# Tidying pass over the two-layer GNN kernel: constants, tensor and semaphore declarations, one scratch tensor's name, and line wrapping

A Trainium2 kernel in raw Bass, reviewed for correctness before it was run.

## The reference

~~~python
import numpy as np
import jax
import jax.numpy as jnp
def _softmax(x, axis=-1):
    return jax.nn.softmax(x, axis=axis)
def _gelu(x):
    return jax.nn.gelu(x, approximate=True)
def _silu(x):
    return jax.nn.silu(x)
def _sigmoid(x):
    return jax.nn.sigmoid(x)
def _layernorm(x, axis=-1, eps=1e-05):
    m = jnp.mean(x, axis=axis, keepdims=True)
    v = jnp.var(x, axis=axis, keepdims=True)
    return (x - m) / jnp.sqrt(v + eps)
def _scatter_add(tgt, idx, src, axis=0):
    return tgt.at[idx].add(src)
def _segment_sum(src, seg, n):
    return jax.ops.segment_sum(src, seg, n)
kernel_name = 'mk_gnn_resnorm_d2_gnn_r64_6d0bc6'
def setup_inputs(seed: int=0):
    np.random.seed(seed)
    _w = jnp.asarray
    def _rec_inputs():
        import jax
        import jax.numpy as jnp
        _gk = jax.random.key(seed)
        x = -0.0002928 + 1 * jax.random.normal(jax.random.fold_in(_gk, 1), (100000, 64), jnp.float32)
        src = jax.random.randint(jax.random.fold_in(_gk, 2), (25000,), 0, 100000, jnp.int32)
        dst = jax.random.randint(jax.random.fold_in(_gk, 3), (25000,), 0, 100000, jnp.int32)
        _o = jnp.argsort(dst, stable=True)
        src = src[_o]
        dst = dst[_o]
        edge_attr_32 = 0.000189758 + 1.00013 * jax.random.normal(jax.random.fold_in(_gk, 11), (25000, 32), jnp.float32)
        edge_weight = jax.random.uniform(jax.random.fold_in(_gk, 13), (25000,), jnp.float32, 0.0, 0.999999)
        edge_weight_n2 = jax.random.uniform(jax.random.fold_in(_gk, 14), (25000,), jnp.float32, 0.0, 0.999999)
        return (x, src, dst, edge_attr_32, edge_weight, edge_weight_n2)
    x, src, dst, edge_attr_32, edge_weight, edge_weight_n2 = _rec_inputs()
    def _L0_gnn_setup():
        import jax, jax.numpy as jnp
        import numpy as np
        N, E, D_IN, D_OUT = (1024, 16384, 64, 64)
        EPS = 1e-08
        key = jax.random.key(seed)
        ks = jax.random.split(key, 8)
        h = jax.random.normal(ks[0], (N, D_IN), dtype=jnp.float32)
        edge_index = jax.random.randint(ks[1], (2, E), 0, N, dtype=jnp.int64 if jax.config.jax_enable_x64 else jnp.int32)
        adj_v = jax.random.uniform(ks[2], (E,), dtype=jnp.float32)
        deg_v = jax.random.uniform(ks[3], (E,), dtype=jnp.float32)
        W = jax.random.normal(ks[4], (D_IN, D_OUT), dtype=jnp.float32) / np.sqrt(D_IN)
        b = jax.random.normal(ks[5], (D_OUT,), dtype=jnp.float32) * 0.01
        deg_coeff = jnp.array([0.5, 0.0], dtype=jnp.float32)
        coeff_param = jnp.zeros((3,), dtype=jnp.float32)
        scale_param = 2.0 * jnp.ones((1,), dtype=jnp.float32)
        return {'h': h, 'edge_index': edge_index, 'adj_v': adj_v, 'deg_v': deg_v, 'W': W, 'b': b, 'deg_coeff': deg_coeff, 'coeff_param': coeff_param, 'scale_param': scale_param}
    _L0_gnn_all = _L0_gnn_setup()
    _L0_gnn_in = {k: v for k, v in _L0_gnn_all.items() if k in ('W', 'b', 'deg_coeff', 'coeff_param', 'scale_param')}
    del _L0_gnn_all
    def _L1_gnn_setup():
        import jax, jax.numpy as jnp
        import numpy as np
        N_NODES = 100000
        N_EDGES = 25000
        NODE_DIM = 64
        EDGE_DIM = 32
        HIDDEN = 64
        key = jax.random.key(seed)
        ks = jax.random.split(key, 12)
        def lin(k, out_d, in_d):
            bound = 1.0 / np.sqrt(in_d)
            kw, kb = jax.random.split(k)
            W = jax.random.uniform(kw, (out_d, in_d), jnp.float32, -bound, bound)
            b = jax.random.uniform(kb, (out_d,), jnp.float32, -bound, bound)
            return (W, b)
        x = jax.random.normal(ks[0], (N_NODES, NODE_DIM), jnp.float32)
        edge_index = jax.random.randint(ks[1], (2, N_EDGES), 0, N_NODES, jnp.int64)
        edge_feat = jax.random.normal(ks[2], (N_EDGES, EDGE_DIM), jnp.float32)
        We1, be1 = lin(ks[3], HIDDEN, NODE_DIM * 2 + EDGE_DIM)
        We2, be2 = lin(ks[4], HIDDEN, HIDDEN)
        Wn1, bn1 = lin(ks[5], HIDDEN, NODE_DIM + HIDDEN)
        Wn2, bn2 = lin(ks[6], HIDDEN, HIDDEN)
        return {'x': x, 'edge_index': edge_index, 'edge_feat': edge_feat, 'We1': We1, 'be1': be1, 'We2': We2, 'be2': be2, 'Wn1': Wn1, 'bn1': bn1, 'Wn2': Wn2, 'bn2': bn2}
    _L1_gnn_all = _L1_gnn_setup()
    _L1_gnn_in = {k: v for k, v in _L1_gnn_all.items() if k in ('We1', 'be1', 'We2', 'be2', 'Wn1', 'bn1', 'Wn2', 'bn2')}
    del _L1_gnn_all
    return {'x': x, 'src': src, 'dst': dst, 'edge_attr_32': edge_attr_32, 'edge_weight': edge_weight, 'edge_weight_n2': edge_weight_n2, 'L0_gnn_W': _L0_gnn_in['W'], 'L0_gnn_b': _L0_gnn_in['b'], 'L0_gnn_deg_coeff': _L0_gnn_in['deg_coeff'], 'L0_gnn_coeff_param': _L0_gnn_in['coeff_param'], 'L0_gnn_scale_param': _L0_gnn_in['scale_param'], 'L1_gnn_We1': _L1_gnn_in['We1'], 'L1_gnn_be1': _L1_gnn_in['be1'], 'L1_gnn_We2': _L1_gnn_in['We2'], 'L1_gnn_be2': _L1_gnn_in['be2'], 'L1_gnn_Wn1': _L1_gnn_in['Wn1'], 'L1_gnn_bn1': _L1_gnn_in['bn1'], 'L1_gnn_Wn2': _L1_gnn_in['Wn2'], 'L1_gnn_bn2': _L1_gnn_in['bn2']}
def reference(x, src, dst, edge_attr_32, edge_weight, edge_weight_n2, L0_gnn_W, L0_gnn_b, L0_gnn_deg_coeff, L0_gnn_coeff_param, L0_gnn_scale_param, L1_gnn_We1, L1_gnn_be1, L1_gnn_We2, L1_gnn_be2, L1_gnn_Wn1, L1_gnn_bn1, L1_gnn_Wn2, L1_gnn_bn2):
    import jax
    import jax.numpy as jnp
    def _L0_gnn_ref(h, edge_index, adj_v, deg_v, W, b, deg_coeff, coeff_param, scale_param):
        import jax, jax.numpy as jnp
        import numpy as np
        N, E, D_IN, D_OUT = (1024, 16384, 64, 64)
        EPS = 1e-08
        n_nodes = h.shape[0]
        Wh = h @ W + b
        row, col = (edge_index[0], edge_index[1])
        sc = jax.nn.softplus(deg_coeff[0] * deg_v + deg_coeff[1])
        Wr = Wh[row]
        Wc = Wh[col]
        dot = jnp.sum(Wr * Wc, axis=-1)
        nr = jnp.sqrt(jnp.sum(Wr * Wr, axis=-1))
        nc = jnp.sqrt(jnp.sum(Wc * Wc, axis=-1))
        sim = dot / jnp.maximum(nr * nc, EPS)
        sim_pos = jax.nn.relu(sim)
        sim_neg = -jax.nn.relu(-sim)
        no_diag = (row != col).astype(Wh.dtype)
        base = adj_v * sc * no_diag
        prop_pos = jax.ops.segment_sum((base * sim_pos)[:, None] * Wc, row, num_segments=n_nodes)
        prop_neg = jax.ops.segment_sum((base * sim_neg)[:, None] * Wc, row, num_segments=n_nodes)
        coeff = jax.nn.softmax(coeff_param)
        scale = jax.nn.softplus(scale_param)
        return scale * (coeff[0] * prop_pos + coeff[1] * prop_neg + coeff[2] * Wh)
    def _L1_gnn_ref(x, edge_index, edge_feat, We1, be1, We2, be2, Wn1, bn1, Wn2, bn2):
        import jax, jax.numpy as jnp
        import numpy as np
        N_NODES = 100000
        N_EDGES = 25000
        NODE_DIM = 64
        EDGE_DIM = 32
        HIDDEN = 64
        row, col = (edge_index[0], edge_index[1])
        m_input = jnp.concatenate([x[row], x[col], edge_feat], axis=-1)
        h = jax.nn.silu(m_input @ We1.T + be1)
        m_ij = jax.nn.silu(h @ We2.T + be2)
        agg = jax.ops.segment_sum(m_ij, row, num_segments=x.shape[0])
        h2 = jax.nn.silu(jnp.concatenate([x, agg], axis=-1) @ Wn1.T + bn1)
        return h2 @ Wn2.T + bn2
    edge_index = jnp.stack([src, dst])
    x = _layernorm(x + _L0_gnn_ref(x, edge_index, edge_weight, edge_weight_n2, L0_gnn_W, L0_gnn_b, L0_gnn_deg_coeff, L0_gnn_coeff_param, L0_gnn_scale_param), axis=-1)
    x = _layernorm(x + _L1_gnn_ref(x, edge_index, edge_attr_32, L1_gnn_We1, L1_gnn_be1, L1_gnn_We2, L1_gnn_be2, L1_gnn_Wn1, L1_gnn_bn1, L1_gnn_Wn2, L1_gnn_bn2), axis=-1)
    return x
_drawn_inputs = setup_inputs
def setup_inputs(seed=0):
    import zlib
    import numpy as np
    out = dict(_drawn_inputs(seed))
    spreads = {'L0_gnn_coeff_param': (0.0, 0.1)}
    factors = {'edge_attr_32': 8.0,
     'edge_weight': 5.346,
     'edge_weight_n2': 8.0,
     'L0_gnn_b': 7.852,
     'L0_gnn_deg_coeff': 8.0,
     'L1_gnn_We1': 8.0,
     'L1_gnn_be1': 41.218,
     'L1_gnn_We2': 8.0,
     'L1_gnn_be2': 64.0,
     'L1_gnn_bn1': 3.562}
    for name, (base, spread) in spreads.items():
        noise = np.random.default_rng([zlib.crc32(name.encode()), seed]).standard_normal(out[name].shape)
        drawn = base * np.exp(spread * noise) if base else spread * noise
        out[name] = jnp.asarray(drawn.astype(out[name].dtype))
    for name, factor in factors.items():
        out[name] = (out[name] * factor).astype(out[name].dtype)
    return out
~~~

## The kernel before

This version passed the check below.

Parts that the change does not touch are left out, as marked.

~~~python
import concourse.bass as bass
from concourse import mybir
from contextlib import ExitStack
F32 = mybir.dt.float32
I32 = mybir.dt.int32
BF16 = mybir.dt.bfloat16
ALU = mybir.AluOpType
ACT = mybir.ActivationFunctionType
AXX = mybir.AxisListType.X
class Chain:
    def __init__(self, eng, sem):
        self.eng, self.sem, self.n, self.passed = eng, sem, 0, 0
    def mark(self, ins):
        ins.then_inc(self.sem, 1)
        self.n += 1
        return self.n
    def need(self, n):
        self.eng.wait_ge(self.sem, self.passed + n)
        self.eng.nop(nofuse=True)
    def step(self, ins):
        self.need(self.mark(ins))
def wait(eng, sem, value):
    if isinstance(value, int) and value <= 0:
        return
    eng.wait_ge(sem, value)
    eng.nop(nofuse=True)
LAG = 5
def over_groups(eng, groups, body, chain=None, per_pass=0):
    pairs = (groups - LAG) // 2
    assert LAG + 2 * pairs == groups
    for i in range(LAG):
        body(i, i % 2, i // 2)
    n = chain.n if chain else 0
    with eng.Fori(0, pairs) as k:
        if chain:
            chain.passed = k * per_pass
        body(k * 2 + LAG, LAG % 2, k + LAG // 2)
        body(k * 2 + LAG + 1, (LAG + 1) % 2, k + (LAG + 1) // 2)
    if chain:
        assert chain.n - n == per_pass, chain.n - n
        chain.n, chain.passed = n + pairs * per_pass, 0
    for i in range(groups, groups + LAG):
        body(i, i % 2, i // 2)
def gnn(nc, x, src, dst, edge_attr, edge_w, edge_w2, W, b, deg_coeff, coeff_param, scale_param,
        We1, be1, We2, be2, Wn1, bn1, Wn2, bn2, out):
    N, F = x.shape
    E, EF = edge_attr.shape
    P = 128
    T = -(-E // P)
    G = 4
    GROUPS = T // G
    assert T == GROUPS * G
    FULL = E // T
    REST = E - FULL * T
    assert FULL == P - 1
    TRASH = N
    R = 8
    CH = P * R
    HALF = GROUPS
    B_STEP = -(-(N - CH - HALF * CH) // (HALF - 1))
    B0 = N - CH - (HALF - 1) * B_STEP
    assert B0 <= HALF * CH and B_STEP <= CH
    EPS_LN, EPS_SIM = 1e-5, 1e-8
    ZR = -(-(N + 2 * P) // (GROUPS * P)) * P
    sums = nc.dram_tensor("prop_sums", [GROUPS * ZR, F], F32, kind="Internal").ap()
    aggs = nc.dram_tensor("message_sums", [GROUPS * ZR, F], F32, kind="Internal").ap()
    src_rows = nc.dram_tensor("src_rows", [1 + T, P], F32, kind="Internal").ap()
    ctx = ExitStack()
    with ctx:
        def sb(name, shape, dt=F32):
            return ctx.enter_context(nc.sbuf_tensor(name, shape, dt))
        def ps(name):
            return ctx.enter_context(nc.psum_tensor(name, [P, 512], F32))
        def sem(name):
            return ctx.enter_context(nc.semaphore(name))
        ident = sb("ident", [P, P])
# ... lines 77 to 84 left out
        wh_w = sb("wh_w", [P, P])
        wc_w = sb("wc_w", [P, F])
        z_w = sb("z_w", [P, P])
        n2_w = sb("n2_w", [P, P])
        brow = sb("brow", [P, F])
        brow_c = sb("brow_c", [P, F])
        zrow = sb("zrow", [P, F])
        be2_row = sb("be2_row", [P, F])
        bn2_row = sb("bn2_row", [P, F])
        bn2_c = sb("bn2_c", [P, F])
        PARTS = (0, 32, 64)
        ones_b = sb("ones_b", [65, P], BF16)
        rows8 = sb("rows8", [65, 2, R, F], BF16)
        part_b = sb("part_b", [P, 2, F], BF16)
        part = sb("part", [P, 2, F])
        left = sb("left", [P, 2, F])
        rmean = sb("rmean", [P, 3])
        be1_col = sb("be1_col", [F, 1])
        bn1_col = sb("bn1_col", [P, 1])
        par = sb("par", [P, 6])
        pe_ = sb("par_e", [P, 8])
        warm = sb("warm", [1, 1])
        cs = sb("cs", [P, 3])
        src_i = sb("src_i", [P, T], I32)
        dst_i = sb("dst_i", [P, T], I32)
        src_f = sb("src_f", [P, T])
        dst_f = sb("dst_f", [P, T])
        base = sb("base", [P, T])
        ew = sb("ew", [P, T])
        ew2 = sb("ew2", [P, T])
        tmp_a = sb("tmp_a", [P, T])
        tmp_b = sb("tmp_b", [P, T])
        gat_idx = sb("gat_idx", [P, T + 2 * G, 2], I32)
        off_trash = sb("off_trash", [P, T])
        sct_idx = sb("sct_idx", [P, T], I32)
        ef = sb("ef", [P, T, EF])
        srct = sb("srct", [P, 2, P])
        y_all = sb("y_all", [P, T, 2 * F])
        stage = y_all[:, 0:9, :]
        gi = [sb(f"gi{q}", [P, G, 2], I32) for q in range(2)]
        si = [sb(f"si{q}", [P, G], I32) for q in range(2)]
# ... lines 126 to 135 left out
        whc = [sb(f"whc{q}", [P, G, F]) for q in range(2)]
        sq = sb("sq", [P, G, 2 * F])
        prod = sb("prod", [P, G, F])
        n2 = sb("n2", [P, G, 2])
        nn = sb("nn", [P, G])
        dot = [sb(f"dot{q}", [P, G]) for q in range(2)]
        sc1 = sb("sc1", [P, G])
        sc2 = sb("sc2", [P, G])
        cnt = sb("cnt", [P, G])
        cnt_x = sb("cnt_x", [P, G // 2])
        msg = sb("msg", [P, G, F])
        x1e = sb("x1e", [P, G, 2 * F])
        sm = [sb(f"sm{q}", [P, G, F]) for q in range(2)]
        NE = 2 * G
        raw = sb("raw", [P, NE + 2 * R])
        rv = sb("rv", [P, NE + 2 * R])
        ry = sb("ry", [P, NE + 2 * R])
        rw = sb("rw", [P, NE + 2 * R])
        xd = sb("xd", [P, R * F])
        xdt = sb("xdt", [P, R * F])
        x1t = sb("x1t", [P, R * F])
        sqd = sb("sqd", [P, R * F])
        sqv = sb("sqv", [P, R * F])
        x1d = [sb(f"x1d{q}", [P, R * F]) for q in range(2)]
        hd = sb("hd", [P, R * F])
        vd = [sb(f"vd{q}", [P, R * F]) for q in range(2)]
        od = sb("od", [P, R * F])
        zero = sb("zero", [P, ZR // P * F])
        p_t, p_x, p_w, p_z, p_s, p_d, p_e, p_o = (ps(n) for n in
                                                  ("p_t", "p_x", "p_w", "p_z", "p_s", "p_d", "p_e", "p_o"))
        pads_set = sem("pads_set"); zero_set = sem("zero_set"); consts_set = sem("consts_set")
        edges_in = sem("edges_in"); rows_in = sem("rows_in"); weights_in = sem("weights_in"); params_in = sem("params_in")
        sums_zero = sem("sums_zero"); aggs_zero = sem("aggs_zero"); ef_in = sem("ef_in")
        wt_ps = sem("wt_ps"); wt_set = sem("wt_set"); weights_set = sem("weights_set")
        srct_ps = sem("srct_ps"); srct_set = sem("srct_set"); src_rows_out = sem("src_rows_out")
        exps = sem("exps"); exp_in = sem("exp_in"); idx_set = sem("idx_set"); src_f_set = sem("src_f_set")
        dve_chain = sem("dve_chain"); pool_chain = sem("pool_chain")
        xd_in = sem("xd_in"); xd_t = sem("xd_t"); xdt_set = sem("xdt_set"); zd_ps = sem("zd_ps")
        sqd_set = sem("sqd_set"); var1_set = sem("var1_set"); x1d_set = sem("x1d_set"); x1d_t = sem("x1d_t")
        x1t_set = sem("x1t_set"); hd_ps = sem("hd_ps"); hd_set = sem("hd_set"); od_ps = sem("od_ps")
        vd_set = sem("vd_set"); sqv_set = sem("sqv_set"); var2_set = sem("var2_set")
        od_set = sem("od_set"); od_out = sem("od_out")
        a_gi = sem("a_gi"); a_xg = [sem("a_xg0"), sem("a_xg1")]
        a_srcb = sem("a_srcb"); a_same = sem("a_same"); a_idx = sem("a_idx")
        a_xt_ps = sem("a_xt_ps"); a_xt = sem("a_xt"); a_wh_ps = sem("a_wh_ps"); a_wh = sem("a_wh"); a_y = sem("a_y")
        a_sq = sem("a_sq"); a_n2 = sem("a_n2"); a_msg = sem("a_msg"); a_sum_ps = sem("a_sum_ps")
        a_sum = sem("a_sum"); a_acc = [sem("a_acc0"), sem("a_acc1")]; a_chain = sem("a_chain")
        b_gi = sem("b_gi"); b_pg = [sem("b_pg0"), sem("b_pg1")]
        b_srcb = sem("b_srcb"); b_same = sem("b_same"); b_v = sem("b_v"); b_sq = sem("b_sq"); b_var = sem("b_var")
        b_x1 = sem("b_x1"); b_ef = sem("b_ef"); b_xt_ps = sem("b_xt_ps"); b_xt = sem("b_xt"); b_keep = sem("b_keep")
        b_h_ps = sem("b_h_ps"); b_h = sem("b_h"); b_m_ps = sem("b_m_ps"); b_m0 = sem("b_m0"); b_m = sem("b_m")
        b_sum_ps = sem("b_sum_ps"); b_sum = sem("b_sum"); b_acc = [sem("b_acc0"), sem("b_acc1")]; b_chain = sem("b_chain")
        c_gi = sem("c_gi"); c_ag = [sem("c_ag0"), sem("c_ag1")]
        c_srcb = sem("c_srcb"); c_idx = sem("c_idx"); c_eq = sem("c_eq"); c_x1 = sem("c_x1"); c_xt_ps = sem("c_xt_ps")
        c_xt = sem("c_xt"); c_h_ps = sem("c_h_ps"); c_h = sem("c_h"); c_o_ps = sem("c_o_ps"); c_v = sem("c_v")
        c_sq = sem("c_sq"); c_var = sem("c_var"); c_out = sem("c_out"); c_sct = [sem("c_sct0"), sem("c_sct1")]
        c_chain = sem("c_chain")
        def min_int(a, b):
            return min(a, b) if isinstance(a, int) else a
        def live(i):
            return not isinstance(i, int) or 0 <= i < GROUPS
        def grp(i):
            return bass.ds(i * G, G)
        def per_edge(a):
            return a[0:FULL * T].rearrange("(p t) -> p t", t=T), a[FULL * T:E].rearrange("(a t) -> a t", a=1)
        def row(a, n=P):
            return a.rearrange("(a f) -> a f", a=1).to_broadcast([n, a.shape[0]])
        def chunk(a, r0):
            return a[bass.ds(r0, CH), :].rearrange("(p r) f -> p (r f)", r=R)
        def chunk_a(i):
            return i * CH
        def chunk_b(i):
# ... lines 208 to 215 left out
        N_EDGE, N_ROWS, N_WEIGHT = 8, 8, 11
        block = ctx.enter_context(nc.Block())
        @block.sync
        def _(sp):
            zeroed = []
            def zero_sums(pieces):
                for _ in range(min(pieces, GROUPS - len(zeroed))):
                    c = len(zeroed)
                    sp.dma_start(sums[c * ZR:(c + 1) * ZR, :].rearrange("(p r) f -> p (r f)", p=P), zero[:, :])\
# ... lines 225 to 229 left out
            for a, t in ((src, src_i), (dst, dst_i), (edge_w, ew), (edge_w2, ew2)):
                whole, rest = per_edge(a)
                sp.dma_start(t[0:FULL, :], whole).then_inc(edges_in, 16)
                sp.dma_start(t[FULL:P, 0:REST], rest).then_inc(edges_in, 16)
                zero_sums(1)
            sp.dma_start(par[:, 0:3], row(coeff_param)).then_inc(params_in, 16)
            sp.dma_start(par[:, 3:4], row(scale_param)).then_inc(params_in, 16)
            sp.dma_start(par[:, 4:6], row(deg_coeff)).then_inc(params_in, 16)
            rows = [(w2x[0:F, :], W), (w2x[F:P, :], W),
                    (brow[:, :], row(b)), (be2_row[:, :], row(be2)), (bn2_row[:, :], row(bn2)),
# ... lines 240 to 243 left out
            for to, of in rows:
                sp.dma_start(to, of).then_inc(rows_in, 16)
            zero_sums(2)
            loads = [(stage[0:F, 0, :], We1[:, 0:P])]
# ... lines 248 to 252 left out
            for k, (to, of) in enumerate(loads):
                sp.dma_start(to, of).then_inc(weights_in, 16)
                if k % 3 == 0:
                    zero_sums(1)
# ... lines 257 to 307 left out
        def _(pool):
# ... lines 309 to 318 left out
            def gather(to, table, index, done):
                nc.gpsimd.indirect_dma_start(to, None, table, bass.IndirectOffsetOnAxis(ap=index, axis=0))\
                    .then_inc(done, 16)
            def add(table, q, j, tile, acc):
# ... lines 323 to 325 left out
                nc.gpsimd.indirect_dma_start(table, bass.IndirectOffsetOnAxis(ap=si[q][:, j:j + 1], axis=0),
                                             sm[q][:, j, :], None, compute_op=ALU.add).then_inc(acc[j % 2], 16)
            def gather_both(table, q, j, done):
                gather(xg[q][:, j, 0:F], table, gi[q][:, j, 0:1], done[q])
# ... lines 330 to 350 left out
            def body_b(i, q, h):
# ... lines 352 to 354 left out
                for half in range(2):
# ... lines 356 to 358 left out
                    if isinstance(i, int) and i == 4 and half == 1:
                        pool.wait_ge(aggs_zero, 16 * GROUPS)
                    adds(aggs, i, q, half, b_sum, b_acc)
            over_groups(pool, GROUPS, body_b)
            for done in b_acc:
                pool.wait_ge(done, 8 * T)
            def body_c(i, q, h):
# ... lines 366 to 371 left out
                for j in range(G):
                    if live(i):
                        gather(xg[q][:, j, F:2 * F], aggs, gi[q][:, j, 0:1], c_ag[q])
                    if live(i - 3):
                        wait(pool, c_sct[j % 2], ((i - 3) * (G // 2) + j // 2) * 16)
                        nc.gpsimd.indirect_dma_start(out, bass.IndirectOffsetOnAxis(ap=si[1 - q][:, j:j + 1], axis=0),
                                                     sm[1 - q][:, j, :], None, bounds_check=N - 1, oob_is_err=False)\
                            .then_inc(c_sct[j % 2], 16)
                if isinstance(i, int) and i == 2:
# ... lines 381 to 385 left out
        def _(pe):
            mm, tr = nc.tensor.matmul, nc.tensor.transpose
            pe.wait_ge(consts_set, 1)
            pe.wait_ge(src_f_set, 1)
            tr(p_t[:, 0:P], src_f[:, 0:P], ident[:, :])
            tr(p_t[0:T - P, P:2 * P], src_f[:, P:T], ident[:, :]).then_inc(srct_ps, 1)
            pe.wait_ge(weights_in, 16 * N_WEIGHT)
            for k in range(9):
                last = tr((p_w, p_z, p_s)[k // 4][:, (k % 4) * P:(k % 4 + 1) * P], stage[:, k, :], ident[:, :])
# ... lines 395 to 413 left out
            def dense_t(d, q):
                wait(pe, x1d_set, d + 1)
                wait(pe, x1t_set, d)
                for k in range(4):
                    last = tr(p_x[:, k * P:(k + 1) * P], x1d[q][:, k * P:(k + 1) * P], ident[:, :])
                last.then_inc(x1d_t, 1)
            def dense_h(d):
# ... lines 421 to 469 left out
            def body_b(i, q, h):
# ... lines 471 to 481 left out
                if live(i - 3):
# ... lines 483 to 485 left out
                    wait(pe, b_same, i - 3 + 1)
                    wait(pe, b_sum, i - 3)
                    group_sum(p_s, 1 - q, b_sum_ps)
                if live(g):
                    wait(pe, b_xt, g + 1)
# ... lines 491 to 520 left out
                    wait(pe, c_h, i + 1)
                    wait(pe, c_v, i)
                    for j in range(G):
                        last = mm(p_z[:, j * F:(j + 1) * F], ht[:, j * P:(j + 1) * P], n2_w[0:F, 0:F],
                                  start=True, stop=True)
                    last.then_inc(c_o_ps, 1)
            over_groups(pe, GROUPS, body_a)
            over_groups(pe, GROUPS, body_b)
            over_groups(pe, GROUPS, body_c)
        @block.scalar
        def _(act):
            A = nc.scalar.activation
            def copy_gi(i, q, done):
                nc.scalar.copy(gi[q][:, :, :], gat_idx[:, grp(i), :]).then_inc(done, 1)
            def first_gi(done):
                copy_gi(0, 0, done)
                copy_gi(1, 1, done)
            act.wait_ge(idx_set, 1)
            first_gi(a_gi)
            act.wait_ge(exp_in, 1)
            A(pe_[:, 0:4], pe_[:, 0:4], ACT.Exp)
            A(tmp_a[:, :], tmp_a[:, :], ACT.Exp).then_inc(exps, 1)
            act.wait_ge(exps, 1)
            A(pe_[:, 3:4], pe_[:, 3:4], ACT.Ln, bias=1.0)
            A(tmp_a[:, :], tmp_a[:, :], ACT.Ln, bias=1.0).then_inc(exps, 1)
            act.wait_ge(exps, 2)
            A(warm[:, :], pe_[0:1, 3:4], ACT.Silu)
            act.wait_ge(srct_ps, 1)
            nc.scalar.copy(srct[:, 0, :], p_t[:, 0:P])
            nc.scalar.copy(srct[0:T - P, 1, :], p_t[0:T - P, P:2 * P]).then_inc(srct_set, 1)
            act.wait_ge(wt_ps, 1)
            nc.scalar.copy(wt[:, 0:4, :].rearrange("p k f -> p (k f)"), p_w[:, :])
            nc.scalar.copy(wt[:, 4:8, :].rearrange("p k f -> p (k f)"), p_z[:, :])
            nc.scalar.copy(wt[:, 8, :], p_s[:, 0:P]).then_inc(wt_set, 1)
            def dense_xt(d):
                wait(act, xd_t, d + 1)
                wait(act, zd_ps, d)
                nc.scalar.copy(xdt[:, :], p_d[:, :]).then_inc(xdt_set, 1)
            def dense_sq(d):
                wait(act, zd_ps, d + 1)
                wait(act, var1_set, d)
                A(sqd[:, :], p_e[:, :], ACT.Square).then_inc(sqd_set, 1)
            def dense_x1t(d):
                wait(act, x1d_t, d + 1)
                wait(act, hd_ps, d)
                nc.scalar.copy(x1t[:, :], p_x[:, :]).then_inc(x1t_set, 1)
            def dense_silu(d):
                wait(act, hd_ps, d + 1)
                wait(act, od_ps, d)
                A(hd[:, :], p_t[:, :], ACT.Silu, bias=bn1_col[:, :]).then_inc(hd_set, 1)
            def dense_sqv(d, q):
                wait(act, vd_set, d + 1)
                wait(act, var2_set, d)
                A(sqv[:, :], vd[q][:, :], ACT.Square).then_inc(sqv_set, 1)
            def keep_sum(p, g, q, sum_ps, acc, done):
                wait(act, sum_ps, g + 1)
# ... lines 577 to 580 left out
            def body_a(i, q, h):
# ... lines 582 to 588 left out
                if live(i - 1):
                    wait(act, a_wh, i)
                    wait(act, a_n2, i - 1)
                    A(sq[:, :, :], wh[:, :, :], ACT.Square).then_inc(a_sq, 1)
                if live(i - 3):
                    dense_silu(i - 3)
# ... lines 595 to 604 left out
            def body_b(i, q, h):
# ... lines 606 to 615 left out
                if live(i - 3):
                    dense_x1t(i - 3 + HALF)
                    wait(act, b_m0, i - 3 + 1)
                    wait(act, b_sum_ps, i - 3)
                    A(msg[:, :, :], prod[:, :, :], ACT.Silu).then_inc(b_m, 1)
                    keep_sum(p_s, i - 3, 1 - q, b_sum_ps, b_acc, b_sum)
                if live(g):
                    wait(act, b_h_ps, g + 1)
                    wait(act, b_m_ps, g)
                    A(ht[:, :], p_w[0:F, :], ACT.Silu, bias=be1_col[:, :]).then_inc(b_h, 1)
                if live(i - 3):
                    dense_silu(i - 3 + HALF)
                if live(i - 4):
                    dense_sqv(i - 4 + HALF, q)
                if live(i):
                    wait(act, b_v, i + 1)
                    wait(act, b_var, i)
                    A(sq[:, :, :], wh[:, :, :], ACT.Square).then_inc(b_sq, 1)
                    copy_gi(i + 2, q, b_gi)
                if live(i - 1):
# ... lines 636 to 640 left out
            def body_c(i, q, h):
# ... lines 642 to 644 left out
                if live(i - 1):
                    wait(act, c_v, i)
                    wait(act, c_var, i - 1)
                    A(sq[:, :, 0:F], wh[:, :, 0:F], ACT.Square).then_inc(c_sq, 1)
                if live(i):
                    wait(act, c_xt_ps, i + 1)
# ... lines 651 to 653 left out
                    wait(act, c_o_ps, i)
                    A(ht[:, :], p_w[0:F, :], ACT.Silu, bias=bn1_col[0:F, :]).then_inc(c_h, 1)
                    copy_gi(i + 2, q, c_gi)
            over_groups(act, GROUPS, body_a)
# ... lines 658 to 662 left out
            first_gi(c_gi)
            for done in b_acc:
                act.wait_ge(done, 8 * T)
            over_groups(act, GROUPS, body_c)
        @block.vector
        def _(dve):
            V = nc.vector
            TT, TS, STT = V.tensor_tensor, V.tensor_scalar, V.scalar_tensor_tensor
            V.memset(zero[:, :], 0.0).then_inc(zero_set, 1)
            V.memset(src_i[96:P, :], N + P - 1)
            V.memset(dst_i[96:P, :], 0)
            V.memset(ew[96:P, :], 0.0)
            V.memset(ew2[96:P, :], 0.0).then_inc(pads_set, 1)
            V.memset(stage, 0.0).then_inc(zero_set, 1)
            ch = Chain(dve, dve_chain)
            ch.step(V.memset(wh_w[:, :], 0.0))
            ch.step(V.memset(z_w[:, :], 0.0))
            ch.step(V.memset(wc_w[:, :], 0.0))
            ch.step(V.memset(n2_w[:, :], 0.0))
            V.memset(ones_b[:, :], 1.0)
            ch.step(V.memset(rows8[:, :, :, :], 0.0))
            dve.wait_ge(consts_set, 1)
            dve.wait_ge(edges_in, 16 * N_EDGE)
            V.tensor_copy(src_f[:, :], src_i[:, :]).then_inc(src_f_set, 1)
            dve.wait_ge(src_f_set, 1)
            ch.step(V.tensor_copy(dst_f[:, :], dst_i[:, :]))
            V.memset(gat_idx[:, T:T + 2 * G, :], 0)
            TS(gat_idx[:, 0:T, 0], src_f[:, :], float(N - 1), None, ALU.min)
            TS(gat_idx[:, 0:T, 1], dst_f[:, :], float(N - 1), None, ALU.min).then_inc(idx_set, 1)
            ch.step(TT(off_trash[:, :].rearrange("p (k g) -> p k g", g=G), src_f[:, :].rearrange("p (k g) -> p k g", g=G),
                       lane[:, :].unsqueeze(1).to_broadcast([P, GROUPS, G]), ALU.subtract))
            dve.wait_ge(params_in, 48)
            ch.step(TS(ew2[:, :], ew2[:, :], par[:, 4:5], par[:, 5:6], ALU.mult, ALU.add))
            ch.step(TS(tmp_b[:, :], ew2[:, :], -1.0, None, ALU.mult))
            ch.step(TT(tmp_a[:, :], ew2[:, :], tmp_b[:, :], ALU.min))
            ch.step(V.tensor_reduce(pe_[:, 4:5], par[:, 0:3], AXX, ALU.max))
            ch.step(TS(pe_[:, 0:3], par[:, 0:3], pe_[:, 4:5], None, ALU.subtract))
            ch.step(TS(pe_[:, 5:6], par[:, 3:4], -1.0, None, ALU.mult))
            TT(pe_[:, 3:4], pe_[:, 5:6], par[:, 3:4], ALU.min).then_inc(exp_in, 1)
            dve.wait_ge(exps, 2)
            ch.step(STT(tmp_b[:, :], ew2[:, :], 0.0, tmp_a[:, :], ALU.max, ALU.add))
            ch.step(TT(base[:, :], tmp_b[:, :], ew[:, :], ALU.mult))
            ch.step(TT(tmp_b[:, :], src_f[:, :], dst_f[:, :], ALU.not_equal))
            ch.step(TT(base[:, :], base[:, :], tmp_b[:, :], ALU.mult))
            ch.step(STT(pe_[:, 6:7], par[:, 3:4], 0.0, pe_[:, 3:4], ALU.max, ALU.add))
            ch.step(V.tensor_reduce(pe_[:, 5:6], pe_[:, 0:3], AXX, ALU.add))
            ch.step(V.reciprocal(pe_[:, 7:8], pe_[:, 5:6]))
            ch.step(TS(cs[:, :], pe_[:, 0:3], pe_[:, 7:8], pe_[:, 6:7], ALU.mult, ALU.mult))
            dve.wait_ge(rows_in, 16 * N_ROWS)
            centred = ((w2c, w2x, wmean[:, :]), (brow_c, brow, rmean[:, 0:1]), (bn2_c, bn2_row, rmean[:, 1:2]))
            for _, of, mean in centred:
                t = ch.mark(V.tensor_reduce(mean, of[:, :], AXX, ALU.add))
            ch.need(t)
            for _, _, mean in centred:
                t = ch.mark(TS(mean, mean, 1.0 / F, None, ALU.mult))
            ch.need(t)
            for to, of, mean in centred:
                ch.mark(TS(to[:, :], of[:, :], mean, None, ALU.subtract))
            ch.step(TT(w2z[:, :], ident[:, 0:F], ident[:, F:P], ALU.add))
            ch.mark(TS(zrow[:, :], brow_c[:, :], cs[:, 2:3], None, ALU.mult))
            ch.step(TS(w2z[:, :], w2z[:, :], -1.0 / F, None, ALU.add))
            for lo, hi in ((0, F), (F, P)):
                ch.mark(V.tensor_copy(wh_w[lo:hi, lo:hi], w2x[lo:hi, :]))
            ch.step(STT(w2z[:, :], w2c[:, :], cs[:, 2:3], w2z[:, :], ALU.mult, ALU.add))
            ch.mark(V.tensor_copy(wc_w[F:P, :], w2c[F:P, :]))
            V.tensor_copy(z_w[0:F, 0:F], w2z[0:F, :])
            V.tensor_copy(z_w[F:P, F:P], w2z[F:P, :]).then_inc(weights_set, 1)
            V.tensor_copy(left[:, 0, :], zrow[:, :])
            ch.step(V.tensor_copy(left[:, 1, :], bn2_c[:, :]))
            for k, p0 in enumerate(PARTS):
                ch.mark(V.tensor_copy(rows8[p0:p0 + 1, :, :, :],
                                      left[p0:p0 + 1, :, :].unsqueeze(2).to_broadcast([1, 2, R, F])))
                if k < 2:
                    ch.step(V.tensor_copy(part_b[:, :, :], left[:, :, :]))
                    ch.step(V.tensor_copy(part[:, :, :], part_b[:, :, :]))
                    ch.step(TT(left[:, :, :], left[:, :, :], part[:, :, :], ALU.subtract))
            dve.wait_ge(wt_set, 1)
            ch.step(V.tensor_reduce(rmean[:, 2:3], wt[:, 8, :], AXX, ALU.add))
            ch.step(TS(rmean[:, 2:3], rmean[:, 2:3], 1.0 / F, None, ALU.mult))
            TS(n2_w[0:F, 0:F], wt[0:F, 8, 0:F], rmean[0:F, 2:3], None, ALU.subtract)
            TS(n2_w[F:P, F:P], wt[F:P, 8, F:P], rmean[F:P, 2:3], None, ALU.subtract).then_inc(weights_set, 1)
            dve.wait_ge(weights_set, 2)
            V.memset(ef[96:P, REST:T, :], 0.0).then_inc(zero_set, 1)
# ... lines 746 to 750 left out
            def rsqrt_step(ch, k):
# ... lines 752 to 754 left out
                if k == 0:
                    ins = TS(w.bitcast(I32), v.bitcast(I32), 1, None, ALU.logical_shift_right)
                elif k == 1:
                    ins = TS(y.bitcast(I32), w.bitcast(I32), -1.0, float(0x5F3759DF), ALU.mult, ALU.add)
                elif k % 3 == 2:
                    ins = TT(w, y, y, ALU.mult)
                elif k % 3 == 0:
                    ins = STT(w, w, -0.5, v, ALU.mult, ALU.mult)
                else:
                    ins = STT(y, w, 1.5, y, ALU.add, ALU.mult)
                ch.root = ch.mark(ins)
            ROOT_STEPS = 11
            def dense_x1(d, q):
                wait(dve, vd_set, d - 1)
                TT(r8(x1d[q]), r8(p_e), bc(ry[:, V1], F), ALU.mult).then_inc(x1d_set, 1)
            def dense_out(d, q):
                wait(dve, od_out, d * 16)
                TT(r8(od), r8(vd[q]), bc(ry[:, V2], F), ALU.mult).then_inc(od_set, 1)
            def dense_v(d, q):
                wait(dve, od_ps, d + 1)
                wait(dve, od_set, d - 1)
                TT(vd[q][:, :], p_o[:, :], x1d[q][:, :], ALU.add).then_inc(vd_set, 1)
            def dense_var1(d):
                wait(dve, sqd_set, d + 1)
                V.tensor_reduce(raw[:, V1], r8(sqd), AXX, ALU.add).then_inc(var1_set, 1)
            def dense_var2(d):
                wait(dve, sqv_set, d + 1)
                V.tensor_reduce(raw[:, V2], r8(sqv), AXX, ALU.add).then_inc(var2_set, 1)
            def same_src(i, q, srcb_in, done):
                wait(dve, srcb_in, i * 16 + 16)
                TT(same[q][:, :, :], srcb[:, :, :], src_f[:, grp(i)].unsqueeze(2).to_broadcast([P, G, P]),
                   ALU.is_equal)
                TT(cross[q][:, :, :], srcb[:, :, :].rearrange("p (k two) e -> p k two e", two=2)[:, :, 0, :],
                   odd(src_f[:, grp(i)]).unsqueeze(2).to_broadcast([P, G // 2, P]), ALU.is_equal).then_inc(done, 1)
            def odd(a):
                return a.rearrange("p (k two) -> p k two", two=2)[:, :, 1]
            def halves(a):
                return a[:, :, :].rearrange("p g (h f) -> p (g h) f", f=F)
            def variances(ch, cols):
                return ch.mark(TS(rv[:, cols], raw[:, cols], 1.0 / F, EPS_LN, ALU.mult, ALU.add))
            ch = Chain(dve, a_chain)
            ch.step(V.memset(raw[:, :], 1.0))
            ch.step(V.memset(rv[:, :], 1.0))
            def body_a(i, q, h):
# ... lines 799 to 812 left out
                if new:
                    wait(dve, a_wh_ps, i)
                    wait(dve, a_sq, i - 1)
                    TT(halves(wh), r8(p_w), brow[:, :].unsqueeze(1).to_broadcast([P, R, F]), ALU.add).then_inc(a_wh, 1)
                root(2)
                if old:
                    wait(dve, a_same, i - 1)
                    t = ch.mark(TT(before[:, :, :], same[q][:, :, :],
                                   lower[:, :].unsqueeze(1).to_broadcast([P, G, P]), ALU.mult))
                root(3)
                if new:
# ... lines 824 to 830 left out
                if old:
                    ch.need(t)
                    ch.mark(V.tensor_reduce(cnt_x[:, :], cross[q][:, :, :], AXX, ALU.add))
                    t = ch.mark(V.tensor_reduce(cnt[:, :], before[:, :, :], AXX, ALU.add))
                root(6)
                if new:
                    wait(dve, a_wh, i)
                    tp = ch.mark(TT(prod[:, :, :], wh[:, :, 0:F], wh[:, :, F:2 * F], ALU.mult))
                if old:
                    ch.need(t)
                    t = ch.mark(TT(odd(cnt[:, :]), odd(cnt[:, :]), cnt_x[:, :], ALU.add))
                root(7)
                if new:
                    ch.need(tp)
                    ch.mark(V.tensor_reduce(dot[1 - q][:, :], prod[:, :, :], AXX, ALU.add))
                if old:
                    ch.need(t)
                    t = ch.mark(STT(cnt[:, :], cnt[:, :], 0.0, off_trash[:, grp(i - 2)], ALU.is_equal, ALU.mult))
                if live(i - 4):
                    dense_v(i - 4, q)
                root(8)
                if new:
                    wait(dve, a_sq, i)
                    V.tensor_reduce(n2[:, :, :].rearrange("p g h -> p (g h)"), halves(sq), AXX, ALU.add).then_inc(a_n2, 1)
                root(9)
                if old:
                    ch.need(t)
                    TT(sct_idx[:, grp(i - 2)], cnt[:, :], lane[:, :], ALU.add).then_inc(a_idx, 1)
                root(10)
                if roots:
                    ch.need(ch.root)
                if old:
                    t = ch.mark(TT(dot[q][:, :], dot[q][:, :], ry[:, 0:G], ALU.mult))
                if live(i - 2):
                    dense_x1(i - 2, q)
                if old:
                    ch.need(t)
                    ch.mark(TS(sc1[:, :], dot[q][:, :], 0.0, cs[:, 0:1], ALU.max, ALU.mult))
                    t = ch.mark(TS(sc2[:, :], dot[q][:, :], 0.0, cs[:, 1:2], ALU.min, ALU.mult))
                if live(i - 5):
                    dense_out(i - 5, 1 - q)
                if old:
                    ch.need(t)
                    t = ch.mark(TT(sc1[:, :], sc1[:, :], sc2[:, :], ALU.add))
                    ch.need(t)
                    t = ch.mark(TT(sc1[:, :], sc1[:, :], base[:, grp(i - 2)], ALU.mult))
                if new:
                    wait(dve, a_n2, i)
                    tn = ch.mark(TT(nn[:, :], n2[:, :, 0], n2[:, :, 1], ALU.mult))
                if old:
                    ch.need(t)
                    wait(dve, a_sum_ps, i - 2)
                    TT(msg[:, :, :], whc[q][:, :, :], bc(sc1[:, :], F), ALU.mult).then_inc(a_msg, 1)
                if new:
                    ch.need(tn)
                    tn = ch.mark(TS(rv[:, 0:G], nn[:, :], EPS_SIM ** 2, None, ALU.max))
                if live(i - 4):
                    dense_var2(i - 4)
                if new:
                    dense_var1(i - 1)
                    ch.need(tn)
            over_groups(dve, GROUPS, body_a, ch, A_STEPS)
            dve.wait_ge(a_sum_ps, GROUPS)
            ch = Chain(dve, b_chain)
            def body_b(i, q, h):
                roots = live(i - 1) or live(i - 5)
# ... lines 897 to 905 left out
                if live(i - 3):
                    wait(dve, b_sum_ps, i - 4)
                    same_src(i - 3, 1 - q, b_srcb, b_same)
                root(1)
# ... lines 910 to 921 left out
                if live(i - 1):
                    wait(dve, b_keep, i - 1)
                    wait(dve, b_xt_ps, i - 1)
                    TT(halves(x1e), halves(wh), bc(ry[:, 0:NE], F), ALU.mult).then_inc(b_x1, 1)
                if live(i - 2):
                    dense_x1(i - 2 + HALF, q)
# ... lines 928 to 935 left out
                if live(i):
                    wait(dve, b_sq, i + 1)
                    V.tensor_reduce(raw[:, 0:NE], halves(sq), AXX, ALU.add).then_inc(b_var, 1)
                if live(i - 1):
                    dense_var1(i - 1 + HALF)
            over_groups(dve, GROUPS, body_b, ch, B_STEPS)
            for done in b_acc:
                dve.wait_ge(done, 8 * T)
            ch = Chain(dve, c_chain)
            def body_c(i, q, h):
                if live(i - 1):
# ... lines 947 to 950 left out
                    wait(dve, c_srcb, i * 16)
                    TT(same[0][:, :, :], srcb[:, :, :], src_f[:, grp(i - 1)].unsqueeze(2).to_broadcast([P, G, P]),
                       ALU.is_equal).then_inc(c_eq, 1)
                    wait(dve, c_sq, i)
                    V.tensor_reduce(raw[:, 0:G], sq[:, :, 0:F], AXX, ALU.add).then_inc(c_var, 1)
                    wait(dve, c_var, i)
                    ch.need(variances(ch, slice(0, NE)))
                    rsqrt_step(ch, 0)
                    t = ch.mark(V.tensor_reduce(cnt[:, :], same[0][:, :, :], AXX, ALU.add))
                    rsqrt_step(ch, 1)
                    ch.need(t)
                    t = ch.mark(TS(cnt[:, :], cnt[:, :], 0.0, float(N), ALU.is_gt, ALU.mult))
                    rsqrt_step(ch, 2)
                    ch.need(t)
                    for done in c_sct:
                        wait(dve, done, (i - 2) * (8 * G))
                    TT(si[1 - q][:, :], cnt[:, :], sct_idx[:, grp(i - 1)], ALU.max).then_inc(c_idx, 1)
                    for k in range(3, ROOT_STEPS):
                        rsqrt_step(ch, k)
                    ch.need(ch.root)
                    TT(sm[1 - q][:, :, :], wh[:, :, 0:F], bc(ry[:, 0:G], F), ALU.mult).then_inc(c_out, 1)
            over_groups(dve, GROUPS, body_c, ch, C_STEPS)
_INS = ['x', 'src', 'dst', 'edge_attr_32', 'edge_weight', 'edge_weight_n2', 'L0_gnn_W', 'L0_gnn_b',
        'L0_gnn_deg_coeff', 'L0_gnn_coeff_param', 'L0_gnn_scale_param', 'L1_gnn_We1', 'L1_gnn_be1', 'L1_gnn_We2',
        'L1_gnn_be2', 'L1_gnn_Wn1', 'L1_gnn_bn1', 'L1_gnn_Wn2', 'L1_gnn_bn2']
_OUTS = [((100000, 64), 'float32')]
A_STEPS, B_STEPS, C_STEPS = 54, 24, 30
def kernel(**inputs):
    import numpy as _np
    import concourse.bacc as _bacc
    from concourse import mybir as _mybir
    from concourse.bass_utils import run_bass_kernel_spmd as _run
    nc = _bacc.Bacc("TRN2", target_bir_lowering=False, num_devices=1)
    arrays, args = {}, []
    for name in _INS:
        a = _np.ascontiguousarray(inputs[name])
        arrays[f"in_{name}_dram"] = a
        args.append(nc.dram_tensor(f"in_{name}_dram", a.shape, _mybir.dt.from_np(a.dtype), kind="ExternalInput").ap())
    for i, (shape, dtype) in enumerate(_OUTS):
        dt = _mybir.dt.from_np(_np.dtype(dtype))
        args.append(nc.dram_tensor(f"out_{i}_dram", shape, dt, kind="ExternalOutput").ap())
    gnn(nc, *args)
    r = _run(nc, [arrays], core_ids=[0])
    return r.results[0]["out_0_dram"]
~~~

## The change

The change cleans up the declarations of the fused two-layer GNN kernel without altering its schedule. The step counts move to the top beside `over_groups`, a constant considered unused is dropped, and the parameter scratch `pe_` becomes `par_work` so that it no longer resembles the tensor-engine handle `pe` or the PSUM tensor `p_e`. The dense buffers are declared in the order in which the pipeline uses them, and over-long lines are wrapped.

~~~diff
--- before.py
+++ after.py
@@ -24,8 +24,9 @@
         return
     eng.wait_ge(sem, value)
     eng.nop(nofuse=True)
 LAG = 5
+A_STEPS, B_STEPS, C_STEPS = 54, 24, 30
 def over_groups(eng, groups, body, chain=None, per_pass=0):
     pairs = (groups - LAG) // 2
     assert LAG + 2 * pairs == groups
     for i in range(LAG):
@@ -52,9 +53,8 @@
     assert T == GROUPS * G
     FULL = E // T
     REST = E - FULL * T
     assert FULL == P - 1
-    TRASH = N
     R = 8
     CH = P * R
     HALF = GROUPS
     B_STEP = -(-(N - CH - HALF * CH) // (HALF - 1))
@@ -101,9 +101,9 @@
         rmean = sb("rmean", [P, 3])
         be1_col = sb("be1_col", [F, 1])
         bn1_col = sb("bn1_col", [P, 1])
         par = sb("par", [P, 6])
-        pe_ = sb("par_e", [P, 8])
+        par_work = sb("par_work", [P, 8])
         warm = sb("warm", [1, 1])
         cs = sb("cs", [P, 3])
         src_i = sb("src_i", [P, T], I32)
         dst_i = sb("dst_i", [P, T], I32)
@@ -152,20 +152,21 @@
         ry = sb("ry", [P, NE + 2 * R])
         rw = sb("rw", [P, NE + 2 * R])
         xd = sb("xd", [P, R * F])
         xdt = sb("xdt", [P, R * F])
+        sqd = sb("sqd", [P, R * F])
+        x1d = [sb(f"x1d{q}", [P, R * F]) for q in range(2)]
         x1t = sb("x1t", [P, R * F])
-        sqd = sb("sqd", [P, R * F])
-        sqv = sb("sqv", [P, R * F])
-        x1d = [sb(f"x1d{q}", [P, R * F]) for q in range(2)]
         hd = sb("hd", [P, R * F])
         vd = [sb(f"vd{q}", [P, R * F]) for q in range(2)]
+        sqv = sb("sqv", [P, R * F])
         od = sb("od", [P, R * F])
         zero = sb("zero", [P, ZR // P * F])
         p_t, p_x, p_w, p_z, p_s, p_d, p_e, p_o = (ps(n) for n in
                                                   ("p_t", "p_x", "p_w", "p_z", "p_s", "p_d", "p_e", "p_o"))
         pads_set = sem("pads_set"); zero_set = sem("zero_set"); consts_set = sem("consts_set")
-        edges_in = sem("edges_in"); rows_in = sem("rows_in"); weights_in = sem("weights_in"); params_in = sem("params_in")
+        edges_in = sem("edges_in"); params_in = sem("params_in")
+        rows_in = sem("rows_in"); weights_in = sem("weights_in")
         sums_zero = sem("sums_zero"); aggs_zero = sem("aggs_zero"); ef_in = sem("ef_in")
         wt_ps = sem("wt_ps"); wt_set = sem("wt_set"); weights_set = sem("weights_set")
         srct_ps = sem("srct_ps"); srct_set = sem("srct_set"); src_rows_out = sem("src_rows_out")
         exps = sem("exps"); exp_in = sem("exp_in"); idx_set = sem("idx_set"); src_f_set = sem("src_f_set")
@@ -183,9 +184,10 @@
         b_gi = sem("b_gi"); b_pg = [sem("b_pg0"), sem("b_pg1")]
         b_srcb = sem("b_srcb"); b_same = sem("b_same"); b_v = sem("b_v"); b_sq = sem("b_sq"); b_var = sem("b_var")
         b_x1 = sem("b_x1"); b_ef = sem("b_ef"); b_xt_ps = sem("b_xt_ps"); b_xt = sem("b_xt"); b_keep = sem("b_keep")
         b_h_ps = sem("b_h_ps"); b_h = sem("b_h"); b_m_ps = sem("b_m_ps"); b_m0 = sem("b_m0"); b_m = sem("b_m")
-        b_sum_ps = sem("b_sum_ps"); b_sum = sem("b_sum"); b_acc = [sem("b_acc0"), sem("b_acc1")]; b_chain = sem("b_chain")
+        b_sum_ps = sem("b_sum_ps"); b_sum = sem("b_sum"); b_acc = [sem("b_acc0"), sem("b_acc1")]
+        b_chain = sem("b_chain")
         c_gi = sem("c_gi"); c_ag = [sem("c_ag0"), sem("c_ag1")]
         c_srcb = sem("c_srcb"); c_idx = sem("c_idx"); c_eq = sem("c_eq"); c_x1 = sem("c_x1"); c_xt_ps = sem("c_xt_ps")
         c_xt = sem("c_xt"); c_h_ps = sem("c_h_ps"); c_h = sem("c_h"); c_o_ps = sem("c_o_ps"); c_v = sem("c_v")
         c_sq = sem("c_sq"); c_var = sem("c_var"); c_out = sem("c_out"); c_sct = [sem("c_sct0"), sem("c_sct1")]
@@ -537,15 +539,15 @@
                 copy_gi(1, 1, done)
             act.wait_ge(idx_set, 1)
             first_gi(a_gi)
             act.wait_ge(exp_in, 1)
-            A(pe_[:, 0:4], pe_[:, 0:4], ACT.Exp)
+            A(par_work[:, 0:4], par_work[:, 0:4], ACT.Exp)
             A(tmp_a[:, :], tmp_a[:, :], ACT.Exp).then_inc(exps, 1)
             act.wait_ge(exps, 1)
-            A(pe_[:, 3:4], pe_[:, 3:4], ACT.Ln, bias=1.0)
+            A(par_work[:, 3:4], par_work[:, 3:4], ACT.Ln, bias=1.0)
             A(tmp_a[:, :], tmp_a[:, :], ACT.Ln, bias=1.0).then_inc(exps, 1)
             act.wait_ge(exps, 2)
-            A(warm[:, :], pe_[0:1, 3:4], ACT.Silu)
+            A(warm[:, :], par_work[0:1, 3:4], ACT.Silu)
             act.wait_ge(srct_ps, 1)
             nc.scalar.copy(srct[:, 0, :], p_t[:, 0:P])
             nc.scalar.copy(srct[0:T - P, 1, :], p_t[0:T - P, P:2 * P]).then_inc(srct_set, 1)
             act.wait_ge(wt_ps, 1)
@@ -688,27 +690,28 @@
             ch.step(V.tensor_copy(dst_f[:, :], dst_i[:, :]))
             V.memset(gat_idx[:, T:T + 2 * G, :], 0)
             TS(gat_idx[:, 0:T, 0], src_f[:, :], float(N - 1), None, ALU.min)
             TS(gat_idx[:, 0:T, 1], dst_f[:, :], float(N - 1), None, ALU.min).then_inc(idx_set, 1)
-            ch.step(TT(off_trash[:, :].rearrange("p (k g) -> p k g", g=G), src_f[:, :].rearrange("p (k g) -> p k g", g=G),
+            ch.step(TT(off_trash[:, :].rearrange("p (k g) -> p k g", g=G),
+                       src_f[:, :].rearrange("p (k g) -> p k g", g=G),
                        lane[:, :].unsqueeze(1).to_broadcast([P, GROUPS, G]), ALU.subtract))
             dve.wait_ge(params_in, 48)
             ch.step(TS(ew2[:, :], ew2[:, :], par[:, 4:5], par[:, 5:6], ALU.mult, ALU.add))
             ch.step(TS(tmp_b[:, :], ew2[:, :], -1.0, None, ALU.mult))
             ch.step(TT(tmp_a[:, :], ew2[:, :], tmp_b[:, :], ALU.min))
-            ch.step(V.tensor_reduce(pe_[:, 4:5], par[:, 0:3], AXX, ALU.max))
-            ch.step(TS(pe_[:, 0:3], par[:, 0:3], pe_[:, 4:5], None, ALU.subtract))
-            ch.step(TS(pe_[:, 5:6], par[:, 3:4], -1.0, None, ALU.mult))
-            TT(pe_[:, 3:4], pe_[:, 5:6], par[:, 3:4], ALU.min).then_inc(exp_in, 1)
+            ch.step(V.tensor_reduce(par_work[:, 4:5], par[:, 0:3], AXX, ALU.max))
+            ch.step(TS(par_work[:, 0:3], par[:, 0:3], par_work[:, 4:5], None, ALU.subtract))
+            ch.step(TS(par_work[:, 5:6], par[:, 3:4], -1.0, None, ALU.mult))
+            TT(par_work[:, 3:4], par_work[:, 5:6], par[:, 3:4], ALU.min).then_inc(exp_in, 1)
             dve.wait_ge(exps, 2)
             ch.step(STT(tmp_b[:, :], ew2[:, :], 0.0, tmp_a[:, :], ALU.max, ALU.add))
             ch.step(TT(base[:, :], tmp_b[:, :], ew[:, :], ALU.mult))
             ch.step(TT(tmp_b[:, :], src_f[:, :], dst_f[:, :], ALU.not_equal))
             ch.step(TT(base[:, :], base[:, :], tmp_b[:, :], ALU.mult))
-            ch.step(STT(pe_[:, 6:7], par[:, 3:4], 0.0, pe_[:, 3:4], ALU.max, ALU.add))
-            ch.step(V.tensor_reduce(pe_[:, 5:6], pe_[:, 0:3], AXX, ALU.add))
-            ch.step(V.reciprocal(pe_[:, 7:8], pe_[:, 5:6]))
-            ch.step(TS(cs[:, :], pe_[:, 0:3], pe_[:, 7:8], pe_[:, 6:7], ALU.mult, ALU.mult))
+            ch.step(STT(par_work[:, 6:7], par[:, 3:4], 0.0, par_work[:, 3:4], ALU.max, ALU.add))
+            ch.step(V.tensor_reduce(par_work[:, 5:6], par_work[:, 0:3], AXX, ALU.add))
+            ch.step(V.reciprocal(par_work[:, 7:8], par_work[:, 5:6]))
+            ch.step(TS(cs[:, :], par_work[:, 0:3], par_work[:, 7:8], par_work[:, 6:7], ALU.mult, ALU.mult))
             dve.wait_ge(rows_in, 16 * N_ROWS)
             centred = ((w2c, w2x, wmean[:, :]), (brow_c, brow, rmean[:, 0:1]), (bn2_c, bn2_row, rmean[:, 1:2]))
             for _, of, mean in centred:
                 t = ch.mark(V.tensor_reduce(mean, of[:, :], AXX, ALU.add))
@@ -850,9 +853,10 @@
                     dense_v(i - 4, q)
                 root(8)
                 if new:
                     wait(dve, a_sq, i)
-                    V.tensor_reduce(n2[:, :, :].rearrange("p g h -> p (g h)"), halves(sq), AXX, ALU.add).then_inc(a_n2, 1)
+                    V.tensor_reduce(n2[:, :, :].rearrange("p g h -> p (g h)"), halves(sq), AXX, ALU.add)\
+                        .then_inc(a_n2, 1)
                 root(9)
                 if old:
                     ch.need(t)
                     TT(sct_idx[:, grp(i - 2)], cnt[:, :], lane[:, :], ALU.add).then_inc(a_idx, 1)
@@ -973,9 +977,8 @@
 _INS = ['x', 'src', 'dst', 'edge_attr_32', 'edge_weight', 'edge_weight_n2', 'L0_gnn_W', 'L0_gnn_b',
         'L0_gnn_deg_coeff', 'L0_gnn_coeff_param', 'L0_gnn_scale_param', 'L1_gnn_We1', 'L1_gnn_be1', 'L1_gnn_We2',
         'L1_gnn_be2', 'L1_gnn_Wn1', 'L1_gnn_bn1', 'L1_gnn_Wn2', 'L1_gnn_bn2']
 _OUTS = [((100000, 64), 'float32')]
-A_STEPS, B_STEPS, C_STEPS = 54, 24, 30
 def kernel(**inputs):
     import numpy as _np
     import concourse.bacc as _bacc
     from concourse import mybir as _mybir
~~~

## The check

The check is the build for the chip, then a run in the instruction-level simulator with its race detector on. The run must end, and the outputs must be finite and agree with the reference within bounds. The ways it can end:

A. it passes
B. a data race: two accesses to the same memory (SBUF, PSUM or DRAM) that nothing orders, a PSUM bank conflict among them
C. a semaphore race: a wait that different increments can meet, or an increment or clear that is not ordered with a wait and can change what the wait sees
D. deadlock or hang: instructions wait on each other for ever, whether the build finds the cycle, the simulator stops, or the run times out
E. NaN or inf turns up in an output or on the way
F. wrong values: finite, but they differ from the reference by more than the check allows
G. a read of memory that was never written or still holds another tile's data, or an access out of bounds
H. the build refuses the kernel: no space, an operand or instruction that the hardware rules do not allow, or a check of the builder such as low-precision accumulation
I. the chip stops the program with an error

## The review, before the run

The diff adds, removes and reorders no instruction, wait or increment. The risks are name resolution, placement in SBUF, semaphore declarations, and a wrapped line that loses a piece.

**Names.** `pe_` had one declaration, three uses on ScalarE (Exp, Ln, `warm`) and eight instructions on VectorE, from the `tensor_reduce` into column 4 to the `TS` that writes `cs`. Every visible use became `par_work` with the same columns. The engine handle `pe` in the tensor block is a separate name and stays.

`TRASH = N` is removed. No visible line reads it: the pads use `N + P - 1`, the final scatter uses `float(N)` and `bounds_check=N - 1`, and `ZR` uses `N + 2 * P`. The likeliest place where it could still be read is the elided Pool setup, where `lane` is probably built as a trash-row base. A leftover use there would be a NameError at build. This is the least trusted place, although deletion beside pure line wrapping looks like removal of an unused local.

**Step counts.** `A_STEPS, B_STEPS, C_STEPS = 54, 24, 30` keeps its values and remains a module global, so `over_groups(dve, GROUPS, body_a, ch, A_STEPS)` resolves. No `ch.mark` or `ch.step` was added or dropped, so `assert chain.n - n == per_pass` sees the same counts. T = 196, GROUPS = 49 and pairs = 22, and 5 + 2·22 = 49 still holds.

**SBUF layout.** The reordered tensors are `sqd`, the two `x1d`, `x1t`, `hd`, the two `vd` and `sqv`. Each is [128, 512] fp32, or 2048 bytes per partition. Permuting equal blocks leaves the total and every other tensor's address unchanged. Visible accesses name a tensor and stay inside its 512 columns: `r8(sqd)`, `x1d[q][:, k * P:(k + 1) * P]` with k < 4, and `sqv[:, :]`. None depends on adjacency. All start at partition 0, so start quadrants do not change. `par_work` keeps the shape [P, 8].

**Semaphores.** `params_in` is declared before `rows_in` and `weights_in`, and `b_chain` moves to its own line. The set is the same, so at most some numbers are swapped. `params_in` still gets 3 × 16 = 48 against `wait_ge(params_in, 48)`. `rows_in` and `weights_in` keep the thresholds `16 * N_ROWS` and `16 * N_WEIGHT`.

**Parameter scratch ordering.**
- VectorE writes columns 4, 0:3 and 5 through `ch.step`, then column 3 with `exp_in`.
- ScalarE waits for `exp_in` = 1. The increment on the `tmp_a` Exp follows the Exp on `par_work` in the same in-order queue, and `wait_ge(exps, 1)` precedes both Ln instructions.
- VectorE waits for `exps` = 2 before reading columns 0:3 and 3.
- The `warm` Silu reads column 3 after the same count. VectorE then writes only columns 5, 6 and 7, so nothing overlaps it.

**Wrapped lines.** The `off_trash` subtraction breaks inside parentheses with all three operands kept. The `n2` reduction ends in a backslash and its `.then_inc(a_n2, 1)` continues the same expression. `a_n2` therefore still rises once per new group, as `wait(dve, a_n2, i)` and ScalarE's `wait(act, a_n2, i - 1)` require.

**Unchanged and therefore safe.** PSUM banks, matmul start flags, index clamping, scatter bounds, gather and accumulate waits, memsets of pads and zero tables, activation functions and all arithmetic are as in the version that passed. No new unwritten bytes or numerics arise.

Chances: A 0.94, B 0.01, C 0.005, D 0.005, E 0.003, F 0.007, G 0.005, H 0.02, I 0.005.

Forecast: A

## The result

The version passed the check.

## Which parts matter

Each of these was run through the same check:

- the change without its part at lines 167 to 187 (from `edges_in = sem("edges_in"); rows_in = sem("rows_in"); weights_in = sem`) of the kernel before: passed the check
- the change without its part at lines 854 to 977 (from `V.tensor_reduce(n2[:, :, :].rearrange("p g h -> p (g h)"), halves(sq),`) of the kernel before: passed the check

## Why

The version holds because every edit leaves the emitted instructions, waits and increments as they were. The kernel before passed the check, so the question is whether each edit really is neutral.

**The scratch name.** The tensor is declared once as `par_work = sb("par_work", [P, 8])`, with the old shape, and every printed use is converted with its columns kept.
- VectorE's last parameter write before ScalarE, into `par_work[:, 3:4]`, carries `.then_inc(exp_in, 1)`. The earlier ones go through `ch.step`. ScalarE waits with `act.wait_ge(exp_in, 1)`.
- ScalarE's two `exps` increments sit on the `tmp_a` instructions, behind those on `par_work` in the same queue. `dve.wait_ge(exps, 2)` precedes VectorE's next reads.
- One use left as `pe_` would have raised a NameError while the kernel was built. No run of that slip is shown.

**The removed constant.** No printed line reads `TRASH`. The pads use `N + P - 1`, and the final scatter uses `float(N)` and `bounds_check=N - 1`. The pass settles the lines left out: an executed line that still read the name would have stopped the build. The same holds for a left-over `pe_`.

**The step counts.** `A_STEPS, B_STEPS, C_STEPS = 54, 24, 30` is a module global in both versions, read only when `gnn` runs. `over_groups` compares each count with the marks of its loop body in `assert chain.n - n == per_pass`. A changed number, or a `ch.mark` lost from one of those loop bodies, would have failed there.

**The wrapped `n2` reduction.** The backslash keeps `.then_inc(a_n2, 1)` attached. The reduction comes first in code order, and `wait(dve, a_n2, i)` follows before `nn` is computed. Had the increment been lost, VectorE would wait there for a count that its own earlier reduction was meant to raise, and ScalarE's `wait(act, a_n2, i - 1)` would lack the same count (not run).

The run without the part at lines 854 to 977 passed. That part holds the wrap and the deletion of the lower constant line. With it left out, the constants are set twice to the same values.

**The semaphore declarations.** `params_in` moves ahead of `rows_in` and `weights_in`, and `b_chain` moves to its own line. Every name is still declared once. `params_in` collects three increments of 16 against `dve.wait_ge(params_in, 48)`. A dropped declaration would have been a NameError. The part at lines 167 to 187 could be left out and the check still passed, so it passes with either form of these declarations.

**The buffer order.** `sqd`, `x1d`, `x1t`, `hd`, `vd`, `sqv` and `od` are each `[P, R * F]`, 512 fp32 columns or 2048 bytes per partition. Permuting them keeps the total. Printed accesses go through the tensor's name and stay inside its columns, for example `x1d[q][:, k * P:(k + 1) * P]` with k below 4. An access that ran past its tensor could have met a new neighbour after the reorder.

**What the evidence does not settle.** No run isolates the rename, the removal of `TRASH` or the buffer reorder. They were in all three passing runs of the change, so they are shown harmless together, not one by one. How the allocator places tensors is not shown. No timing is shown.

## On a chip

Nothing shown ran on a chip. The change adds no instruction, and the printed lines show no new question there. An older one stays: the Trainium skill's page "DMA: Bandwidth & Descriptors" says that an accumulating scatter with a repeated row in one DMA keeps only one addend on trn2, and the lines that would show unique rows in `add` are partly left out.

## The review in hindsight

The forecast of A was right. The deciding step was the opening one: "The diff adds, removes and reorders no instruction, wait or increment." It reduced the question to names, placement and wrapped lines, and each was then checked against a number or a line: 48 for `params_in`, 2048 bytes for every moved buffer, the unchanged step counts.

The removal of `TRASH` was rightly given the least trust, since only left-out lines could still read it. The pass shows that no executed line does.

One statement went further than the code printed. That permuting equal blocks "leaves the total and every other tensor's address unchanged" assumes an allocator that places tensors in the order of declaration, which is not shown. The conclusion did not need it: the next step, that visible accesses name a tensor and stay within its columns, carries it for the printed lines.

## What to carry to other kernels

In a tidying change, first establish that the sequence of instructions, waits and increments is the same; then check what is left, including every use of a renamed or deleted name, every completion increment on a wrapped line, and the value and scope of every moved constant. When buffers are declared in a new order, compare their sizes and look for accesses that leave their own tensor. The Trainium skill's page "SBUF — State Buffer" says that an access past a row's end runs on into whatever is allocated next in the same partition, so a new order can change what such an access hits.
